# A change to a kernel

A Trainium2 kernel in raw Bass. Each change is traced through the code before it is run; then its result is given, and at the end why.

## The inputs

From the reference program:

~~~python
kernel_name = 'mk_lm_tower_d1_tok_ids768_r4_317f6e'
~~~

The reference program's inputs, by name, type and shape:

~~~text
x: int32 [16, 128]
mask_BS_i1_0: int32 [16, 128]
L0_tok_tok_table: float32 [30522, 192]
L0_tok_seg_table: float32 [2, 192]
L0_tok_pos_table: float32 [128, 192]
L0_tok_gamma: float32 [192]
L0_tok_beta: float32 [192]
L0_attn_qA: float32 [192, 48]
L0_attn_qB: float32 [48, 192]
L0_attn_kA: float32 [192, 48]
L0_attn_kB: float32 [48, 192]
L0_attn_vA: float32 [192, 48]
L0_attn_vB: float32 [48, 192]
L0_attn_o_w: float32 [192, 192]
L0_ffn_w_fc: float32 [768, 192]
L0_ffn_b_fc: float32 [768]
L0_ffn_w_proj: float32 [192, 768]
L0_ffn_b_proj: float32 [192]
L0_ffn_alpha_e: float32 [3]
L0_ffn_alpha_r: float32 [3]
~~~

## The kernel

This version passes the check below. Lines that stand in the diff are not repeated here, as marked.

~~~python
import concourse.bass as bass
from concourse import mybir
from contextlib import ExitStack
B, T, D = 16, 128, 192
HEADS, HD = 6, 32
RANK = 48
HID = 768
KH = D // 2
HPB = HEADS // 2
PB = 512
VW = HD + 1
GROUP = 4
NG = B // GROUP
GT = GROUP * T
HC = HID // 128
EPS = 1e-5
MASKED = -1e30
SCALE = float(HD) ** -0.5
# ... lines 19 to 26 stand in the diff
    fp32, bf16 = mybir.dt.float32, mybir.dt.bfloat16
    ALU, ACT, AX = mybir.AluOpType, mybir.ActivationFunctionType, mybir.AxisListType
    ctx = ExitStack()
    with ctx:
        def sb(name, shape, dt=fp32):
            return ctx.enter_context(nc.sbuf_tensor(name, shape, dt))
        def sem(name):
            return ctx.enter_context(nc.semaphore(name))
        ids_sb = sb("ids_sb", [T, B], mybir.dt.int32)
        seg_i = sb("seg_i", [T, B], mybir.dt.int32)
        seg_f = sb("seg_f", [T, B])
        seg_rows = sb("seg_rows", [T, 2 * D])
        seg_diff = sb("seg_diff", [T, D])
        pos_sb = sb("pos_sb", [T, D])
        gamma_sb = sb("gamma_sb", [T, D])
        beta_sb = sb("beta_sb", [T, D])
        projA = sb("projA", [RANK, 3 * D])
        projB = sb("projB", [RANK, 3 * D])
        wqkv = sb("wqkv", [KH, 2 * 3 * D])
        wo_sb = sb("wo_sb", [KH, 2 * D])
        fc_raw = sb("fc_raw", [KH, 2 * HID])
        w0 = sb("w0", [KH, 2 * HID])
        proj_raw = sb("proj_raw", [128, HC * D])
        w1 = sb("w1", [128, HC * D])
        bfc_sb = sb("bfc_sb", [128, HC])
        b0 = sb("b0", [128, HC])
        bproj_sb = sb("bproj_sb", [T, D])
        b1 = sb("b1", [T, D])
        alphas = sb("alphas", [NC9, 2])
        m_in_sb = sb("m_in_sb", [NC9, D])
        m_out_sb = sb("m_out_sb", [NC9, HID])
        mix = sb("mix", [NC9, D + 1])
        ones9 = sb("ones9", [NC9, T])
        cos_sb = sb("cos_sb", [T, HD])
        sin_sb = sb("sin_sb", [T, HD])
        ident = sb("ident", [128, 128])
        ident_b = sb("ident_b", [128, 128], bf16)
        causal = sb("causal", [128, T], bf16)
        half_neg = sb("half_neg", [T, 1])
        eps_sb = sb("eps_sb", [T, 1])
        H = sb("H", [T, B * D])
        seg_add = sb("seg_add", [T, D])
        emb_sum = sb("emb_sum", [T, D])
        bn = [sb(f"bn{k}", [T, 6]) for k in range(3)]
        mv = [sb(f"mv{k}", [T, 2]) for k in range(3)]
        ve = [sb(f"ve{k}", [T, 1]) for k in range(3)]
        rstd = [sb(f"rstd{k}", [T, 1]) for k in range(3)]
        x1 = sb("x1", [T, D])
        x1T = sb("x1T", [KH, 2 * T])
        cos_part = sb("cos_part", [T, 2 * D])
        sin_part = sb("sin_part", [T, 2 * D])
        qk = sb("qk", [T, 2 * D])
        qkT = sb("qkT", [KH, 4 * T])
        vaug = sb("vaug", [T, B * HEADS * VW])
        smax = sb("smax", [T, HEADS])
        nmax = sb("nmax", [T, HEADS])
        p = sb("p", [T, HEADS * T])
        pT = sb("pT", [T, HEADS * T])
        rsum = sb("rsum", [T, HEADS])
        o = sb("o", [T, D])
        oT = sb("oT", [KH, 2 * T])
        x2 = sb("x2", [T, D])
        x2T = sb("x2T", [KH, 2 * B * T])
        hT = sb("hT", [128, HC * GT])
        def pb(name, banks=1):
            return ctx.enter_context(nc.psum_tensor(name, [128, banks * PB], fp32))
        ps_qk, ps_v, ps_pv, ps_ow, ps_x = (pb(f"ps_{n}")[:, :] for n in ("qk", "v", "pv", "ow", "x"))
        ps_s = pb("ps_s", HPB)
        s_bank = [ps_s[:, j * PB:(j + 1) * PB] for j in range(HPB)]
        s_all = ps_s[:, :].rearrange("p (j n) -> p j n", j=HPB)[:, :, 0:2 * T]
        ps_w = [ps_qk, ps_v, *s_bank, ps_pv]
        ps_c = [ps_ow, ps_x]
        ps_h = [ps_x, *s_bank[:2]]
        ps_y = [ps_qk, ps_v, ps_pv, ps_ow]
        ids_in = sem("ids_in")
        emb_in = sem("emb_in")
        attn_in = sem("attn_in")
        rope_in = sem("rope_in")
        ffn_in = sem("ffn_in")
        tok_in = [sem(f"tok_in{b}") for b in range(B)]
        tok_rows = sem("tok_rows")
        pool_c = sem("pool_c")
        consts_done = sem("consts_done")
        seg_done = sem("seg_done")
        wqkv_ps = sem("wqkv_ps")
        wqkv_done = sem("wqkv_done")
        mix_done = sem("mix_done")
        coef_ps = sem("coef_ps")
        coef_used = sem("coef_used")
        emb_done = sem("emb_done")
        stats = [sem(f"stats{k}") for k in range(3)]
        rstd_done = [sem(f"rstd_done{k}") for k in range(3)]
        ve_done = [sem(f"ve_done{k}") for k in range(3)]
        bn_done = [sem(f"bn_done{k}") for k in range(3)]
        seg_added = sem("seg_added")
        emb_summed = sem("emb_summed")
        scaled = sem("scaled")
        h1_done = sem("h1_done")
        rope_parts = sem("rope_parts")
        smax_done = sem("smax_done")
        rsum_done = sem("rsum_done")
        norm0_done = sem("norm0_done")
        h0_done = sem("h0_done")
        x1_done = sem("x1_done")
        x1T_ps = sem("x1T_ps")
        x1T_done = sem("x1T_done")
        qk_ps = sem("qk_ps")
        v_ps = sem("v_ps")
        v_done = sem("v_done")
        qk_done = sem("qk_done")
        qkT_ps = sem("qkT_ps")
        qkT_done = sem("qkT_done")
        s_ps = sem("s_ps")
        max_done = sem("max_done")
        p_done = sem("p_done")
        pT_ps = sem("pT_ps")
        pT_done = sem("pT_done")
        pv_ps = sem("pv_ps")
        o_done = sem("o_done")
        oT_ps = sem("oT_ps")
        oT_done = sem("oT_done")
        ow_ps = sem("ow_ps")
        x2_done = sem("x2_done")
        x2T_ps = sem("x2T_ps")
        x2T_done = sem("x2T_done")
        res_done = sem("res_done")
        h_ps = sem("h_ps")
        h_done = sem("h_done")
        h_used = sem("h_used")
        y_done = sem("y_done")
        stored = sem("stored")
# ... lines 158 to 166 stand in the diff
                step(t)
        def wait_apart(eng, sem, count):
            if not isinstance(count, int):
                eng.wait_ge(sem, 1)
            eng.wait_ge(sem, count)
        def is_row(t, d):
            return not isinstance(t, int) or 0 <= t - d < B
        def later(t, d=0):
            return not isinstance(t, int) or t - d >= 1
        @block.sync
        def _(sp):
            sp.dma_start(ids_sb[:, :], ids).then_inc(ids_in, 16)
            sp.dma_start(seg_i[:, :], seg).then_inc(emb_in, 16)
            sp.dma_start(seg_rows[:, :], seg_table.partition_broadcast(T)).then_inc(emb_in, 16)
            sp.dma_start(pos_sb[:, :], pos_table).then_inc(emb_in, 16)
            sp.dma_start(gamma_sb[:, :], gamma.partition_broadcast(T)).then_inc(emb_in, 16)
            sp.dma_start(beta_sb[:, :], beta.partition_broadcast(T)).then_inc(emb_in, 16)
            sp.dma_start(cos_sb[:, :], rope_cos).then_inc(rope_in, 16)
            sp.dma_start(sin_sb[:, :], rope_sin).then_inc(rope_in, 16)
            for b in range(B):
                sp.wait_ge(tok_in[b], 16)
                sp.sem_inc(tok_rows, 1)
            with sp.Fori(0, NG) as g:
                sp.wait_ge(y_done, g * GROUP + GROUP)
                sp.dma_start(out[bass.ts(g, GROUP), :, :].rearrange("b t d -> t b d"),
                             H[:, bass.ts(g, GROUP * D)].rearrange("t (b d) -> t b d", d=D))\
                  .then_inc(stored, 16)
            sp.wait_ge(stored, 16 * NG)
# ... lines 195 to 204 stand in the diff
            pool.memset(vaug[:, :], 1.0).then_inc(pool_c, 1)
            pool.memset(half_neg[:, :], -0.5).then_inc(pool_c, 1)
            pool.memset(eps_sb[:, :], EPS).then_inc(pool_c, 1)
            pool.memset(ones9[:, :], 1.0).then_inc(pool_c, 1)
            pool.wait_ge(pool_c, 7)
            for m in (ident, ident_b):
                pool.affine_select(out=m[:, :], in_=m[:, :], compare_op=ALU.not_equal, fill=1.0, base=0,
                                   pattern=[[-1, 128]], channel_multiplier=1).then_inc(consts_done, 1)
            pool.affine_select(out=causal[:, :], in_=causal[:, :], compare_op=ALU.is_ge, fill=MASKED, base=0,
                               pattern=[[-1, T]], channel_multiplier=1).then_inc(consts_done, 1)
            pool.wait_ge(seg_done, 3)
            def inv_std(k, b):
                wait_apart(pool, stats[k], b + 1)
                pool.tensor_tensor(ve[k][:, :], mv[k][:, 1:2], eps_sb[:, :], ALU.add).then_inc(ve_done[k], 1)
                pool.wait_ge(ve_done[k], b + 1)
# ... lines 220 to 225 stand in the diff
                                       seg_f[:, bass.ds(b, 1)].to_broadcast([T, D]), ALU.mult)\
                        .then_inc(seg_added, 1)
                    wait_apart(pool, seg_added, b + 1)
                    pool.tensor_tensor(emb_sum[:, :], seg_add[:, :], pos_sb[:, :], ALU.add)\
                        .then_inc(emb_summed, 1)
# ... lines 231 to 250 stand in the diff
            act.dma_start(projB[:, :], qkvB).then_inc(attn_in, 16)
            act.dma_start(wo_sb[:, :].rearrange("p (c n) -> p c n", c=2),
                          o_w.rearrange("(c p) n -> p c n", p=KH)).then_inc(attn_in, 16)
            act.dma_start(alphas[:, 0:1], alpha_e).then_inc(ffn_in, 16)
            act.dma_start(alphas[:, 1:2], alpha_r).then_inc(ffn_in, 16)
            act.dma_start(m_in_sb[:, :], m_in).then_inc(ffn_in, 16)
            act.dma_start(m_out_sb[:, :], m_out).then_inc(ffn_in, 16)
            act.dma_start(fc_raw[:, :].rearrange("p (c n) -> p c n", c=2),
                          w_fc.rearrange("(c p) n -> p c n", p=KH)).then_inc(ffn_in, 16)
            act.dma_start(proj_raw[:, :].rearrange("p (c n) -> p c n", c=HC),
                          w_proj.rearrange("(c p) n -> p c n", p=128)).then_inc(ffn_in, 16)
            act.dma_start(bfc_sb[:, :], b_fc).then_inc(ffn_in, 16)
            act.dma_start(bproj_sb[:, :], b_proj.partition_broadcast(T)).then_inc(ffn_in, 16)
            for n in range(6):
                act.wait_ge(wqkv_ps, n + 1)
                c, j = n % 2, n // 2
                act.copy(wqkv[:, c * 3 * D + j * D:c * 3 * D + (j + 1) * D], ps_w[n][0:KH, 0:D])\
                   .then_inc(wqkv_done, 1)
# ... lines 269 to 303 stand in the diff
                if is_row(t, LAG_S):
                    b = t - LAG_S
                    act.wait_ge(max_done, b + 1)
                    if later(t, LAG_S):
                        act.wait_ge(pT_ps, b)
                    for h in range(HEADS):
                        e = act.activation(p[:, h * T:(h + 1) * T],
# ... lines 311 to 316 stand in the diff
                if later(g, 0):
                    act.wait_ge(h_used, (g - 1) * HC + m + 1)
                act.activation(hT[:, m * GT:(m + 1) * GT], ps_h[m % 3][:, :], ACT.Gelu_apprx_tanh,
                               bias=b0[:, m:m + 1]).then_inc(h_done, 1)
            for m in range(HC):
                gelu(0, m)
            with act.Fori(1, NG) as g:
                for m in range(HC):
                    gelu(g, m)
        @block.vector
        def _(dve):
            dve.wait_ge(emb_in, 5 * 16)
            dve.tensor_copy(seg_f[:, :], seg_i[:, :]).then_inc(seg_done, 1)
# ... lines 330 to 354 stand in the diff
                wait_apart(dve, bn_done[k], b + 1)
                dve.bn_aggr(mv[k][:, :], bn[k][:, :]).then_inc(stats[k], 1)
            def normalize(k, b, dst, x, done):
                dve.wait_ge(rstd_done[k], b + 1)
# ... lines 359 to 380 stand in the diff
                    sp3 = sin_part[:, :].rearrange("p (h e) -> p h e", e=HD)
                    half = HD // 2
                    dve.wait_ge(qk_ps, b + 1)
                    if later(t, 0):
                        dve.wait_ge(qk_done, b)
                    dve.tensor_tensor(cos_part[:, :].rearrange("p (h e) -> p h e", e=HD), q3,
                                      cos_sb[:, :].unsqueeze(1).to_broadcast([T, 2 * HEADS, HD]), ALU.mult)\
                       .then_inc(rope_parts, 1)
                    dve.tensor_tensor(sp3[:, :, 0:half], q3[:, :, half:HD],
                                      sin_sb[:, 0:half].unsqueeze(1).to_broadcast([T, 2 * HEADS, half]),
                                      ALU.mult).then_inc(rope_parts, 1)
                    dve.tensor_tensor(sp3[:, :, half:HD], q3[:, :, 0:half],
                                      sin_sb[:, half:HD].unsqueeze(1).to_broadcast([T, 2 * HEADS, half]),
                                      ALU.mult).then_inc(rope_parts, 1)
                    dve.wait_ge(rope_parts, 3 * b + 3)
                    if later(t, 0):
                        dve.wait_ge(qkT_ps, b)
                    dve.tensor_tensor(qk[:, :], cos_part[:, :], sin_part[:, :], ALU.add).then_inc(qk_done, 1)
                if is_row(t, LAG_S):
                    b = t - LAG_S
                    dve.wait_ge(s_ps, b + 1)
                    dve.tensor_reduce(smax[:, :].rearrange("p (j c) -> p j c", c=2),
                                      s_all.rearrange("p j (c k) -> p j c k", k=T), AX.X, ALU.max)\
                       .then_inc(smax_done, 1)
                    dve.wait_ge(smax_done, b + 1)
                    if later(t, LAG_S):
                        dve.wait_ge(p_done, b)
                    dve.tensor_scalar(nmax[:, :], smax[:, :], -SCALE, None, ALU.mult).then_inc(max_done, 1)
                if is_row(t, LAG_PV):
                    b = t - LAG_PV
                    pv3 = ps_pv[:, 0:HEADS * VW].rearrange("p (h e) -> p h e", e=VW)
                    dve.wait_ge(pv_ps, b + 1)
                    dve.reciprocal(rsum[:, :].unsqueeze(2), pv3[:, :, HD:VW]).then_inc(rsum_done, 1)
                    dve.wait_ge(rsum_done, b + 1)
                    if later(t, LAG_PV):
                        dve.wait_ge(oT_ps, b)
# ... lines 417 to 444 stand in the diff
        def _(pe):
            pe.wait_ge(attn_in, 3 * 16)
            for n in range(6):
# ... lines 448 to 528 stand in the diff
                    if later(t, LAG_S):
                        pe.wait_ge(pT_done, b)
                    for c in range(2):
                        for j in range(HPB):
                            pe.matmul(s_bank[j][:, c * T:(c + 1) * T], ident_b[:, :], causal[:, :],
                                      start=True, stop=False)
                        for j in range(HPB):
                            part = slice(j * HD, (j + 1) * HD)
                            mm = pe.matmul(s_bank[j][:, c * T:(c + 1) * T], qkT[part, c * T:(c + 1) * T],
# ... lines 538 to 543 stand in the diff
                    pe.wait_ge(v_done, b + 1)
                    if later(t, LAG_PV):
                        pe.wait_ge(oT_done, b)
                    for h in range(HEADS):
                        s = 2 * (h % HPB) + h // HPB
                        mm = pe.matmul(ps_pv[:, h * VW:(h + 1) * VW], pT[:, s * T:(s + 1) * T],
# ... lines 550 to 556 stand in the diff
                    pe.wait_ge(h_done, n - 2)
                for c in range(2):
                    mm = pe.matmul(ps_h[m % 3][:, :], w0[:, c * HID + m * 128:c * HID + (m + 1) * 128],
                                   x2T[:, bass.ds(g * GT + c * (B * T), GT)], start=(c == 0), stop=(c == 1))
                mm.then_inc(h_ps, 1)
            def result(g, m):
                pe.wait_ge(h_done, g * HC + m + 1)
                if m == 0 and later(g, 0):
                    pe.wait_ge(y_done, g * GROUP)
                for r in range(GROUP):
                    mm = pe.matmul(ps_y[r][:, 0:D], hT[:, m * GT + r * T:m * GT + (r + 1) * T],
                                   w1[:, m * D:(m + 1) * D], start=(m == 0), stop=(m == HC - 1))
                mm.then_inc(h_used, 1)
            for m in range(HC):
                hidden(0, m, m)
            def overlapped(g):
                for m in range(HC):
                    hidden(g + 1, m, (g + 1) * HC + m)
                    result(g, m)
            overlapped(0)
            with pe.Fori(1, NG - 1) as g:
                overlapped(g)
            for m in range(HC):
                result(NG - 1, m)
def kernel(**inputs):
    import numpy as np
    import concourse.bacc as bacc
    from concourse.bass_utils import run_bass_kernel_spmd
    a = {k: np.asarray(v) for k, v in inputs.items()}
    t = lambda k: a[k].T
    f = np.float32
    inv = f(1.0) / np.power(f(10000.0), np.arange(0, HD, 2, dtype=f) / f(HD))
    angle = np.outer(np.arange(T, dtype=f), inv).astype(f)
    cos, sin = np.cos(angle).astype(f), np.sin(angle).astype(f)
    arrays = {
        "ids": t("x"),
        "seg": t("mask_BS_i1_0"),
        "tok_table": a["L0_tok_tok_table"],
        "seg_table": a["L0_tok_seg_table"].reshape(-1),
        "pos_table": a["L0_tok_pos_table"][:T],
        "gamma": a["L0_tok_gamma"],
        "beta": a["L0_tok_beta"],
        "qkvA": np.concatenate([t("L0_attn_qA"), t("L0_attn_kA"), t("L0_attn_vA")], axis=1),
        "qkvB": np.concatenate([a["L0_attn_qB"], a["L0_attn_kB"], a["L0_attn_vB"]], axis=1),
        "o_w": a["L0_attn_o_w"],
        "w_fc": t("L0_ffn_w_fc"),
        "b_fc": a["L0_ffn_b_fc"].reshape(HC, 128).T,
        "w_proj": t("L0_ffn_w_proj"),
        "b_proj": a["L0_ffn_b_proj"],
        "alpha_e": np.repeat(a["L0_ffn_alpha_e"], len(RATIOS))[:, None],
        "alpha_r": np.tile(a["L0_ffn_alpha_r"], len(EMBEDS))[:, None],
        "m_in": np.array([[d < e for d in range(D)] for e in EMBEDS for _ in RATIOS], dtype=f),
        "m_out": np.array([[h < r * e for h in range(HID)] for e in EMBEDS for r in RATIOS], dtype=f),
        "rope_cos": np.concatenate([cos, cos], axis=1),
        "rope_sin": np.concatenate([-sin, sin], axis=1),
    }
    arrays = {k: np.ascontiguousarray(v) for k, v in arrays.items()}
    nc = bacc.Bacc("TRN2", target_bir_lowering=False, num_devices=1)
    args = [nc.dram_tensor(f"in_{k}", v.shape, mybir.dt.from_np(v.dtype), kind="ExternalInput").ap()
            for k, v in arrays.items()]
    out = nc.dram_tensor("out_0", (B, T, D), mybir.dt.float32, kind="ExternalOutput").ap()
    lm_layer(nc, *args, out)
    r = run_bass_kernel_spmd(nc, [{f"in_{k}": v for k, v in arrays.items()}], core_ids=[0])
    return r.results[0]["out_0"]
~~~

## The check

Each version is built for the chip and then run in the instruction-level simulator with its race detector on. The run must end, and the outputs must be finite and agree with the reference within bounds. A version can fail by a data race, a semaphore race, a deadlock, NaN or inf, wrong values, a read of memory that it has not written, or a refusal by the build. The simulator fills memory that was never written with NaN and refuses most reads of bytes that still belong to an earlier tile.

## Change 1, to the kernel above

~~~diff
--- before.py
+++ after.py
@@ -19,8 +19,10 @@
 EMBEDS, RATIOS = (96, 144, 192), (2, 3, 4)
 NC9 = len(EMBEDS) * len(RATIOS)
 LAG_S, LAG_PV, LAG_OW, LAG_X2 = 1, 2, 3, 4
-LEAD_EMB, LEAD_LN0, LEAD_LN1 = 3, 2, 1
+LEAD_EMB, LEAD_ST0, LEAD_LN0, LEAD_LN1 = 4, 3, 2, 1
 FIRST, LAST = -LEAD_EMB, B - 1 + LAG_X2
+COEF_STEPS = {0: range(0, 3), 1: range(3, 7), 2: range(7, 4 + HC + 1)}
+AHEAD = 3
 STEADY = (LAG_X2 + 1, B - LEAD_EMB)
 def lm_layer(nc, ids, seg, tok_table, seg_table, pos_table, gamma, beta, qkvA, qkvB, o_w,
              w_fc, b_fc, w_proj, b_proj, alpha_e, alpha_r, m_in, m_out, rope_cos, rope_sin, out):
@@ -158,9 +160,11 @@
         block = ctx.enter_context(nc.Block())
         def row(t, b):
             return t[:, bass.ts(b, D)]
-        def pipeline(eng, step):
+        def pipeline(eng, step, after=None):
             for t in range(FIRST, STEADY[0]):
                 step(t)
+                if after:
+                    after(t)
             with eng.Fori(STEADY[0], STEADY[1]) as t:
                 step(t)
             for t in range(STEADY[1], LAST + 1):
@@ -195,10 +199,12 @@
         @block.gpsimd
         def _(pool):
             pool.wait_ge(ids_in, 16)
-            for b in range(B):
+            def gather(b):
                 pool.indirect_dma_start(out=row(H, b), out_offset=None, in_=tok_table,
                                         in_offset=bass.IndirectOffsetOnAxis(ap=ids_sb[:, b:b + 1], axis=0))\
                     .then_inc(tok_in[b], 16)
+            for b in range(AHEAD):
+                gather(b)
             pool.memset(ident[:, :], 0.0).then_inc(pool_c, 1)
             pool.memset(ident_b[:, :], 0.0).then_inc(pool_c, 1)
             pool.memset(causal[:, :], 0.0).then_inc(pool_c, 1)
@@ -220,6 +226,14 @@
                 pool.tensor_tensor(rstd[k][:, :], ve[k][:, :], half_neg[:, :], ALU.pow)\
                     .then_inc(rstd_done[k], 1)
             def step(t):
+                if is_row(t, -LEAD_LN0):
+                    b = t + LEAD_LN0
+                    wait_apart(pool, norm0_done, b + 1)
+                    pool.tensor_tensor(row(H, b), row(H, b), gamma_sb[:, :], ALU.mult).then_inc(scaled, 1)
+                    wait_apart(pool, scaled, b + 1)
+                    pool.tensor_tensor(row(H, b), row(H, b), beta_sb[:, :], ALU.add).then_inc(h0_done, 1)
+                if is_row(t, -LEAD_ST0):
+                    inv_std(0, t + LEAD_ST0)
                 if is_row(t, -LEAD_EMB):
                     b = t + LEAD_EMB
                     pool.tensor_tensor(seg_add[:, :], seg_diff[:, :],
@@ -231,20 +245,19 @@
                     wait_apart(pool, emb_summed, b + 1)
                     pool.wait_ge(tok_rows, b + 1)
                     pool.tensor_tensor(row(H, b), row(H, b), emb_sum[:, :], ALU.add).then_inc(emb_done, 1)
-                    inv_std(0, b)
+                if is_row(t, LAG_OW):
+                    inv_std(2, t - LAG_OW)
                 if is_row(t, -LEAD_LN0):
-                    b = t + LEAD_LN0
-                    wait_apart(pool, norm0_done, b + 1)
-                    pool.tensor_tensor(row(H, b), row(H, b), gamma_sb[:, :], ALU.mult).then_inc(scaled, 1)
-                    wait_apart(pool, scaled, b + 1)
-                    pool.tensor_tensor(row(H, b), row(H, b), beta_sb[:, :], ALU.add).then_inc(h0_done, 1)
-                    inv_std(1, b)
-                if is_row(t, LAG_OW):
-                    b = t - LAG_OW
-                    inv_std(2, b)
-                    wait_apart(pool, x2_done, b + 1)
-                    pool.tensor_tensor(row(H, b), row(H, b), b1[:, :], ALU.add).then_inc(res_done, 1)
-            pipeline(pool, step)
+                    inv_std(1, t + LEAD_LN0)
+            def more_rows(t):
+                for b in range(AHEAD + (t - FIRST) * 2, min(AHEAD + (t - FIRST) * 2 + 2, B)):
+                    gather(b)
+            pipeline(pool, step, more_rows)
+            with pool.Fori(0, NG) as g:
+                wait_apart(pool, x2_done, g * GROUP + GROUP)
+                rows = H[:, bass.ts(g, GROUP * D)].rearrange("t (b d) -> t b d", d=D)
+                pool.tensor_tensor(rows, rows, b1[:, :].unsqueeze(1).to_broadcast([T, GROUP, D]), ALU.add)\
+                    .then_inc(res_done, 1)
         @block.scalar
         def _(act):
             act.dma_start(projA[:, :], qkvA).then_inc(attn_in, 16)
@@ -269,35 +282,6 @@
             def step(t):
                 if is_row(t, 0):
                     b = t
-                    act.wait_ge(x1T_ps, b + 1)
-                    if later(t, 0):
-                        act.wait_ge(v_ps, b)
-                    act.copy(x1T[:, :], ps_v[0:KH, 0:2 * T]).then_inc(x1T_done, 1)
-                if is_row(t, LAG_S):
-                    b = t - LAG_S
-                    act.wait_ge(qkT_ps, b + 1)
-                    if later(t, LAG_S):
-                        act.wait_ge(s_ps, b)
-                    act.copy(qkT[:, :], ps_qk[0:KH, 0:4 * T]).then_inc(qkT_done, 1)
-                if is_row(t, LAG_OW):
-                    b = t - LAG_OW
-                    act.wait_ge(oT_ps, b + 1)
-                    if later(t, LAG_OW):
-                        act.wait_ge(ow_ps, b)
-                    act.copy(oT[:, :], ps_pv[0:KH, 0:2 * T]).then_inc(oT_done, 1)
-                if is_row(t, LAG_X2):
-                    b = t - LAG_X2
-                    act.wait_ge(x2T_ps, b + 1)
-                    act.copy(x2T[:, :].rearrange("p (c n) -> p c n", c=2)[:, :, bass.ts(b, T)],
-                             ps_ow[0:KH, 0:2 * T].rearrange("p (c n) -> p c n", c=2)).then_inc(x2T_done, 1)
-                if is_row(t, LAG_PV):
-                    b = t - LAG_PV
-                    act.wait_ge(pT_ps, b + 1)
-                    if later(t, LAG_PV):
-                        act.wait_ge(pv_ps, b)
-                    act.copy(pT[:, :].rearrange("p (j n) -> p j n", j=HPB), s_all).then_inc(pT_done, 1)
-                if is_row(t, 0):
-                    b = t
                     act.wait_ge(v_ps, b + 1)
                     act.copy(vaug[:, bass.ts(b, HEADS * VW)].rearrange("p (h e) -> p h e", e=VW)[:, :, 0:HD],
                              ps_v[:, 0:D].rearrange("p (h e) -> p h e", e=HD)).then_inc(v_done, 1)
@@ -311,6 +295,35 @@
                                            s_bank[h // 2][:, (h % 2) * T:(h % 2 + 1) * T],
                                            ACT.Exp, bias=nmax[:, h:h + 1], scale=SCALE)
                     e.then_inc(p_done, 1)
+                if is_row(t, -LEAD_LN1):
+                    b = t + LEAD_LN1
+                    act.wait_ge(x1T_ps, b + 1)
+                    if later(t, -LEAD_LN1):
+                        act.wait_ge(qk_ps, b)
+                    act.copy(x1T[:, :], ps_v[0:KH, 0:2 * T]).then_inc(x1T_done, 1)
+                if is_row(t, 0):
+                    b = t
+                    act.wait_ge(qkT_ps, b + 1)
+                    if later(t):
+                        act.wait_ge(s_ps, b)
+                    act.copy(qkT[:, :], ps_qk[0:KH, 0:4 * T]).then_inc(qkT_done, 1)
+                if is_row(t, LAG_S):
+                    b = t - LAG_S
+                    act.wait_ge(pT_ps, b + 1)
+                    if later(t, LAG_S):
+                        act.wait_ge(pv_ps, b)
+                    act.copy(pT[:, :].rearrange("p (j n) -> p j n", j=HPB), s_all).then_inc(pT_done, 1)
+                if is_row(t, LAG_PV):
+                    b = t - LAG_PV
+                    act.wait_ge(oT_ps, b + 1)
+                    if later(t, LAG_PV):
+                        act.wait_ge(ow_ps, b)
+                    act.copy(oT[:, :], ps_pv[0:KH, 0:2 * T]).then_inc(oT_done, 1)
+                if is_row(t, LAG_X2):
+                    b = t - LAG_X2
+                    act.wait_ge(x2T_ps, b + 1)
+                    act.copy(x2T[:, :].rearrange("p (c n) -> p c n", c=2)[:, :, bass.ts(b, T)],
+                             ps_ow[0:KH, 0:2 * T].rearrange("p (c n) -> p c n", c=2)).then_inc(x2T_done, 1)
             pipeline(act, step)
             def gelu(g, m):
                 act.wait_ge(h_ps, g * HC + m + 1)
@@ -330,25 +343,6 @@
             dve.tensor_tensor(pos_sb[:, :], pos_sb[:, :], seg_rows[:, 0:D], ALU.add).then_inc(seg_done, 1)
             dve.tensor_tensor(seg_diff[:, :], seg_rows[:, D:2 * D], seg_rows[:, 0:D], ALU.subtract)\
                .then_inc(seg_done, 1)
-            dve.wait_ge(ffn_in, 8 * 16)
-            dve.tensor_scalar(mix[:, 0:D], m_in_sb[:, :], alphas[:, 0:1], alphas[:, 1:2], ALU.mult, ALU.mult)\
-               .then_inc(mix_done, 1)
-            dve.tensor_tensor(mix[:, D:D + 1], alphas[:, 0:1], alphas[:, 1:2], ALU.mult).then_inc(mix_done, 1)
-            for n in range(4):
-                dve.wait_ge(coef_ps, n + 1)
-                k, w = n, HID // 2
-                dve.tensor_tensor(w0[:, k * w:(k + 1) * w], fc_raw[:, k * w:(k + 1) * w],
-                                  ps_c[n % 2][0:KH, 0:w], ALU.mult).then_inc(coef_used, 1)
-            for m in range(HC):
-                n = 4 + m
-                dve.wait_ge(coef_ps, n + 1)
-                dve.tensor_tensor(w1[:, m * D:(m + 1) * D], proj_raw[:, m * D:(m + 1) * D],
-                                  ps_c[n % 2][:, 0:D], ALU.mult)
-                dve.tensor_tensor(b0[:, m:m + 1], bfc_sb[:, m:m + 1], ps_c[n % 2][:, D:D + 1], ALU.mult)\
-                   .then_inc(coef_used, 1)
-            n = 4 + HC
-            dve.wait_ge(coef_ps, n + 1)
-            dve.tensor_tensor(b1[:, :], bproj_sb[:, :], ps_c[n % 2][:, 0:D], ALU.mult).then_inc(coef_used, 1)
             dve.wait_ge(rope_in, 2 * 16)
             def layer_stats(k, b, x):
                 dve.bn_stats(bn[k][:, :], x).then_inc(bn_done[k], 1)
@@ -359,22 +353,25 @@
                 dve.tensor_scalar(dst, x, mv[k][:, 0:1], rstd[k][:, 0:1], ALU.subtract, ALU.mult)\
                    .then_inc(done, 1)
             def step(t):
+                if is_row(t, -LEAD_LN0):
+                    b = t + LEAD_LN0
+                    normalize(0, b, row(H, b), row(H, b), norm0_done)
+                if is_row(t, LAG_X2):
+                    b = t - LAG_X2
+                    if later(t, LAG_X2):
+                        dve.wait_ge(x2T_ps, b)
+                    normalize(2, b, x2[:, :], row(H, b), x2_done)
                 if is_row(t, -LEAD_LN1):
                     b = t + LEAD_LN1
                     if later(t, -LEAD_LN1):
                         dve.wait_ge(x1T_ps, b)
                     normalize(1, b, x1[:, :], row(H, b), x1_done)
-                if is_row(t, -LEAD_LN0):
-                    b = t + LEAD_LN0
-                    normalize(0, b, row(H, b), row(H, b), norm0_done)
-                if is_row(t, LAG_OW):
-                    b = t - LAG_OW
-                    dve.wait_ge(ow_ps, b + 1)
-                    dve.tensor_tensor(row(H, b), row(H, b), ps_ow[:, 0:D], ALU.add).then_inc(h1_done, 1)
-                    wait_apart(dve, h1_done, b + 1)
-                    if later(t, LAG_OW):
-                        dve.wait_ge(x2_done, b)
-                    layer_stats(2, b, row(H, b))
+                if is_row(t, -LEAD_ST0):
+                    b = t + LEAD_ST0
+                    wait_apart(dve, emb_done, b + 1)
+                    if later(t, -LEAD_ST0):
+                        dve.wait_ge(norm0_done, b)
+                    layer_stats(0, b, row(H, b))
                 if is_row(t, 0):
                     b = t
                     q3 = ps_qk[:, 0:2 * D].rearrange("p (h e) -> p h e", e=HD)
@@ -417,28 +414,48 @@
                     dve.tensor_tensor(o[:, :].rearrange("p (h e) -> p h e", e=HD), pv3[:, :, 0:HD],
                                       rsum[:, :].unsqueeze(2).to_broadcast([T, HEADS, HD]), ALU.mult)\
                        .then_inc(o_done, 1)
-                if is_row(t, -LEAD_EMB):
-                    b = t + LEAD_EMB
-                    wait_apart(dve, emb_done, b + 1)
-                    if later(t, -LEAD_EMB):
-                        dve.wait_ge(norm0_done, b)
-                    layer_stats(0, b, row(H, b))
+                if is_row(t, LAG_OW):
+                    b = t - LAG_OW
+                    dve.wait_ge(ow_ps, b + 1)
+                    dve.tensor_tensor(row(H, b), row(H, b), ps_ow[:, 0:D], ALU.add).then_inc(h1_done, 1)
+                    wait_apart(dve, h1_done, b + 1)
+                    if later(t, LAG_OW):
+                        dve.wait_ge(x2_done, b)
+                    layer_stats(2, b, row(H, b))
                 if is_row(t, -LEAD_LN0):
                     b = t + LEAD_LN0
                     wait_apart(dve, h0_done, b + 1)
                     if later(t, -LEAD_LN0):
                         dve.wait_ge(x1_done, b)
                     layer_stats(1, b, row(H, b))
-                if is_row(t, LAG_OW):
-                    b = t - LAG_OW
-                    if later(t, LAG_OW):
-                        dve.wait_ge(x2T_ps, b)
-                    normalize(2, b, x2[:, :], row(H, b), x2_done)
-            pipeline(dve, step)
+            def mix_weights(t):
+                if t == FIRST:
+                    dve.wait_ge(ffn_in, 8 * 16)
+                    dve.tensor_scalar(mix[:, 0:D], m_in_sb[:, :], alphas[:, 0:1], alphas[:, 1:2],
+                                      ALU.mult, ALU.mult).then_inc(mix_done, 1)
+                    dve.tensor_tensor(mix[:, D:D + 1], alphas[:, 0:1], alphas[:, 1:2], ALU.mult)\
+                       .then_inc(mix_done, 1)
+                for n in COEF_STEPS.get(t, ()):
+                    dve.wait_ge(coef_ps, n + 1)
+                    src = ps_c[n % 2]
+                    if n < 4:
+                        w = slice(n * HID // 2, (n + 1) * HID // 2)
+                        dve.tensor_tensor(w0[:, w], fc_raw[:, w], src[0:KH, 0:HID // 2], ALU.mult)\
+                           .then_inc(coef_used, 1)
+                    elif n < 4 + HC:
+                        m = n - 4
+                        w = slice(m * D, (m + 1) * D)
+                        dve.tensor_tensor(w1[:, w], proj_raw[:, w], src[:, 0:D], ALU.mult)
+                        dve.tensor_tensor(b0[:, m:m + 1], bfc_sb[:, m:m + 1], src[:, D:D + 1], ALU.mult)\
+                           .then_inc(coef_used, 1)
+                    else:
+                        dve.tensor_tensor(b1[:, :], bproj_sb[:, :], src[:, 0:D], ALU.mult)\
+                           .then_inc(coef_used, 1)
+            pipeline(dve, step, mix_weights)
             with dve.Fori(0, NG) as g:
                 dve.wait_ge(h_used, g * HC + HC)
+                dve.wait_ge(res_done, g + 1)
                 for r in range(GROUP):
-                    dve.wait_ge(res_done, g * GROUP + r + 1)
                     x = H[:, bass.ds(g * (GROUP * D) + r * D, D)]
                     dve.tensor_tensor(x, x, ps_y[r][:, 0:D], ALU.add).then_inc(y_done, 1)
         @block.tensor
@@ -448,81 +465,22 @@
                 c, j = n % 2, n // 2
                 pe.matmul(ps_w[n][0:KH, 0:D], projA[:, j * D + c * KH:j * D + (c + 1) * KH],
                           projB[:, j * D:(j + 1) * D], start=True, stop=True).then_inc(wqkv_ps, 1)
-            pe.wait_ge(mix_done, 2)
             pe.wait_ge(consts_done, 3)
-            w = HID // 2
-            for n in range(4 + HC + 1):
-                if n >= 2:
-                    pe.wait_ge(coef_used, n - 1)
-                dst = ps_c[n % 2]
-                if n < 4:
-                    c, k = n // 2, n % 2
-                    mm = pe.matmul(dst[0:KH, 0:w], mix[:, c * KH:(c + 1) * KH], m_out_sb[:, k * w:(k + 1) * w],
-                                   start=True, stop=True)
-                elif n < 4 + HC:
-                    m = n - 4
-                    mm = pe.matmul(dst[:, 0:D + 1], m_out_sb[:, m * 128:(m + 1) * 128], mix[:, :],
-                                   start=True, stop=True)
-                else:
-                    mm = pe.matmul(dst[:, 0:D], ones9[:, :], mix[:, 0:D], start=True, stop=True)
-                mm.then_inc(coef_ps, 1)
             pe.wait_ge(wqkv_done, 6)
             def step(t):
                 if is_row(t, 0):
                     b = t
-                    pe.wait_ge(x1_done, b + 1)
-                    if later(t, 0):
-                        pe.wait_ge(v_done, b)
+                    pe.wait_ge(x1T_done, b + 1)
                     for c in range(2):
-                        mm = pe.transpose(ps_v[0:KH, c * T:(c + 1) * T], x1[:, c * KH:(c + 1) * KH], ident[:, :])
-                    mm.then_inc(x1T_ps, 1)
-                if is_row(t, LAG_S):
-                    b = t - LAG_S
-                    pe.wait_ge(qk_done, b + 1)
-                    for c in range(4):
-                        mm = pe.transpose(ps_qk[0:KH, c * T:(c + 1) * T], qk[:, c * KH:(c + 1) * KH], ident[:, :])
-                    mm.then_inc(qkT_ps, 1)
-                if is_row(t, LAG_OW):
-                    b = t - LAG_OW
-                    pe.wait_ge(o_done, b + 1)
-                    for c in range(2):
-                        mm = pe.transpose(ps_pv[0:KH, c * T:(c + 1) * T], o[:, c * KH:(c + 1) * KH], ident[:, :])
-                    mm.then_inc(oT_ps, 1)
-                if is_row(t, LAG_X2):
-                    b = t - LAG_X2
-                    pe.wait_ge(x2_done, b + 1)
-                    for c in range(2):
-                        mm = pe.transpose(ps_ow[0:KH, c * T:(c + 1) * T], x2[:, c * KH:(c + 1) * KH], ident[:, :])
-                    mm.then_inc(x2T_ps, 1)
-                if is_row(t, LAG_PV):
-                    b = t - LAG_PV
-                    pe.wait_ge(p_done, b + 1)
-                    for h in range(HEADS):
-                        mm = pe.transpose(s_bank[h // 2][:, (h % 2) * T:(h % 2 + 1) * T],
-                                          p[:, h * T:(h + 1) * T], ident[:, :])
-                    mm.then_inc(pT_ps, 1)
-                if is_row(t, LAG_OW):
-                    b = t - LAG_OW
-                    pe.wait_ge(oT_done, b + 1)
-                    if later(t, LAG_OW):
-                        pe.wait_ge(x2T_done, b)
-                    for c in range(2):
-                        mm = pe.matmul(ps_ow[:, 0:D], oT[:, c * T:(c + 1) * T], wo_sb[:, c * D:(c + 1) * D],
-                                       start=(c == 0), stop=(c == 1))
-                    mm.then_inc(ow_ps, 1)
-                if is_row(t, 0):
-                    b = t
-                    pe.wait_ge(x1T_done, b + 1)
+                        mm = pe.matmul(ps_v[:, 0:D], x1T[:, c * T:(c + 1) * T],
+                                       wqkv[:, c * 3 * D + 2 * D:(c + 1) * 3 * D], start=(c == 0), stop=(c == 1))
+                    mm.then_inc(v_ps, 1)
                     if later(t, 0):
                         pe.wait_ge(qkT_done, b)
                     for c in range(2):
                         mm = pe.matmul(ps_qk[:, 0:2 * D], x1T[:, c * T:(c + 1) * T],
                                        wqkv[:, c * 3 * D:c * 3 * D + 2 * D], start=(c == 0), stop=(c == 1))
                     mm.then_inc(qk_ps, 1)
-                    for c in range(2):
-                        mm = pe.matmul(ps_v[:, 0:D], x1T[:, c * T:(c + 1) * T],
-                                       wqkv[:, c * 3 * D + 2 * D:(c + 1) * 3 * D], start=(c == 0), stop=(c == 1))
-                    mm.then_inc(v_ps, 1)
                 if is_row(t, LAG_S):
                     b = t - LAG_S
                     pe.wait_ge(qkT_done, b + 1)
@@ -538,6 +496,17 @@
                                            qkT[part, (2 + c) * T:(3 + c) * T], start=False,
                                            stop=True)
                     mm.then_inc(s_ps, 1)
+                if is_row(t, LAG_OW):
+                    b = t - LAG_OW
+                    pe.wait_ge(oT_done, b + 1)
+                    if later(t, LAG_X2):
+                        pe.wait_ge(x2T_done, b - 1)
+                    elif later(t, LAG_OW):
+                        pe.wait_ge(h1_done, b)
+                    for c in range(2):
+                        mm = pe.matmul(ps_ow[:, 0:D], oT[:, c * T:(c + 1) * T], wo_sb[:, c * D:(c + 1) * D],
+                                       start=(c == 0), stop=(c == 1))
+                    mm.then_inc(ow_ps, 1)
                 if is_row(t, LAG_PV):
                     b = t - LAG_PV
                     pe.wait_ge(pT_done, b + 1)
@@ -550,7 +519,63 @@
                                        vaug[:, bass.ds(b * (HEADS * VW) + h * VW, VW)], start=True, stop=True,
                                        skip_group_check=True)
                     mm.then_inc(pv_ps, 1)
-            pipeline(pe, step)
+                if is_row(t, 0):
+                    b = t
+                    pe.wait_ge(qk_done, b + 1)
+                    for c in range(4):
+                        mm = pe.transpose(ps_qk[0:KH, c * T:(c + 1) * T], qk[:, c * KH:(c + 1) * KH], ident[:, :])
+                    mm.then_inc(qkT_ps, 1)
+                if is_row(t, -LEAD_LN1):
+                    b = t + LEAD_LN1
+                    pe.wait_ge(x1_done, b + 1)
+                    if later(t, -LEAD_LN1):
+                        pe.wait_ge(v_done, b)
+                    for c in range(2):
+                        mm = pe.transpose(ps_v[0:KH, c * T:(c + 1) * T], x1[:, c * KH:(c + 1) * KH], ident[:, :])
+                    mm.then_inc(x1T_ps, 1)
+                if is_row(t, LAG_PV):
+                    b = t - LAG_PV
+                    pe.wait_ge(o_done, b + 1)
+                    for c in range(2):
+                        mm = pe.transpose(ps_pv[0:KH, c * T:(c + 1) * T], o[:, c * KH:(c + 1) * KH], ident[:, :])
+                    mm.then_inc(oT_ps, 1)
+                if is_row(t, LAG_X2):
+                    b = t - LAG_X2
+                    pe.wait_ge(x2_done, b + 1)
+                    if not isinstance(b, int) or b + 1 < B:
+                        pe.wait_ge(h1_done, b + 2)
+                    else:
+                        pe.wait_ge(x2T_done, b)
+                    for c in range(2):
+                        mm = pe.transpose(ps_ow[0:KH, c * T:(c + 1) * T], x2[:, c * KH:(c + 1) * KH], ident[:, :])
+                    mm.then_inc(x2T_ps, 1)
+                if is_row(t, LAG_S):
+                    b = t - LAG_S
+                    pe.wait_ge(p_done, b + 1)
+                    for h in range(HEADS):
+                        mm = pe.transpose(s_bank[h // 2][:, (h % 2) * T:(h % 2 + 1) * T],
+                                          p[:, h * T:(h + 1) * T], ident[:, :])
+                    mm.then_inc(pT_ps, 1)
+            def coefficients(t):
+                for n in COEF_STEPS.get(t, ()):
+                    pe.wait_ge(mix_done, 2)
+                    if n >= 2:
+                        pe.wait_ge(coef_used, n - 1)
+                    dst = ps_c[n % 2]
+                    if n < 4:
+                        c, k, w = n // 2, n % 2, HID // 2
+                        mm = pe.matmul(dst[0:KH, 0:w], mix[:, c * KH:(c + 1) * KH],
+                                       m_out_sb[:, k * w:(k + 1) * w], start=True, stop=True)
+                    elif n < 4 + HC:
+                        m = n - 4
+                        mm = pe.matmul(dst[:, 0:D + 1], m_out_sb[:, m * 128:(m + 1) * 128], mix[:, :],
+                                       start=True, stop=True)
+                    else:
+                        mm = pe.matmul(dst[:, 0:D], ones9[:, :], mix[:, 0:D], start=True, stop=True)
+                    mm.then_inc(coef_ps, 1)
+                if t == LAG_OW - 1:
+                    pe.wait_ge(coef_used, 4 + HC + 1)
+            pipeline(pe, step, coefficients)
             pe.wait_ge(x2T_done, B)
             def hidden(g, m, n):
                 if not isinstance(n, int) or n >= 3:
~~~

### Trace

1. Inventory, in diff order.
 - Constants: `LEAD_EMB` 4, new `LEAD_ST0` 3, `FIRST` -4, `LAST` 19, `STEADY` (5, 12), `COEF_STEPS`, `AHEAD`.
 - `pipeline` gains `after(t)`, run only for t = -4..4.
 - Pool: three gathers up front, the rest in `more_rows`; step order changed; the `b1` add moves to a loop over groups; `res_done` now counts groups.
 - ACT: six copies reordered; x1T one step earlier, with qkT, pT and oT also moved a step.
 - DVE: weight mixing moves to `mix_weights`; norms and stats reordered; the last loop waits `res_done` g+1.
 - PE: coefficient matmuls move to `coefficients`; transposes move after the matmuls; ps_ow gets new waits on `h1_done` and `x2T_done`.

2. Do the steady indices stay in range? For t = 5..11, EMB rows are 9..15, ST0 8..14, X2 1..7. The static tail t = 12..19 goes through `0 <= t - d < B`. Every row is covered once: EMB has static rows 0..8, then 9..15.

3. Is each row gathered once, in time? `AHEAD + (t - FIRST) * 2` gives 3,4 at t=-4; 5,6 at -3; 11,12 at 0; 13,14 at 1; 15 at 2; nothing at 3 and 4. Row 3 is needed at t=-1, row 15 at t=11. The reader has `pool.wait_ge(tok_rows, b + 1)`, fed by SP after the full 16 of `tok_in[b]`. Each DMA has its own semaphore, so no partial count can satisfy the wait.

4. Pool scratch. Without `inv_std(0, b)` straight after the embedding, does emb_sum get rewritten while the last add reads it? Step t+1 first runs `inv_std(0, t + LEAD_ST0)`, which is the same row b, and waits stats[0] b+1. DVE gave that after `wait_apart(dve, emb_done, b + 1)`. The add is complete by then. For rstd[0], stats of row b follow `dve.wait_ge(norm0_done, b)`, so row b-1's rstd has been read. Stats 1 and 2 have the same guards through x1_done and x2_done.

5. Counts those guards need at step t: V4 wants norm0_done t+3, supplied by normalize of row t+2 at the top of the step. Stats 1 wants x1_done t+2, supplied by row t+1 above it. Stats 2 wants x2_done t-3, supplied by row t-4 above it. All three are earlier on DVE itself.

6. x1T and ps_v. ACT writes x1T row t+1 after `qk_ps` t+1, row t's qk matmul. The v matmul now precedes it on PE, and matmuls complete in program order, so both reads are over. PE transposes x1 row t+1 into ps_v after `v_done` t+1, the vaug copy of row t. The v matmul follows `x1T_done`. Row 0 enters at t=-1 with no predecessor except the weight products, closed by `pe.wait_ge(wqkv_done, 6)`.

7. ps_qk and qkT. The qk matmul waits qkT_done b; the transpose waits qk_done b+1, after all rope reads. ACT rewrites qkT after s_ps b, which PE signals for row t-1 before this step's transpose. Closed.

8. s banks, p, pT. Scores of row t-1 wait pT_done t-1 (copied at step t-1). Exp follows max_done, and the transposes follow p_done. The p rewrite waits pT_ps b; the pT rewrite waits pv_ps b, whose PV matmul is earlier in the same step.

9. ps_pv, o, oT. PV of row t-2 waits oT_done t-2, copied at step t-1. The o transpose waits o_done. The oT rewrite waits ow_ps t-2, which is row t-3's matmul in this step, before the o transpose.

10. ps_ow is the riskiest bank: matmul, DVE add, transpose, ACT copy.
 - t=3: row 0 matmul. Coefficients used this bank; at t=2 `pe.wait_ge(coef_used, 4 + HC + 1)` is 11, all uses.
 - t=4: row 1 matmul waits h1_done 1. Then the x2 transpose of row 0 waits h1_done 2, so DVE has read row 1.
 - t=5: row 2 matmul waits x2T_done 1; transpose of row 1 waits h1_done 3.
 - t=18: matmul row 15 waits x2T_done 14, transpose of row 14 waits h1_done 16.
 - t=19: `pe.wait_ge(x2T_done, b)` is 15, so ACT has copied row 14.
 No two engines can be in the bank unordered. The Trainium skill's PSUM page says a collision is per bank and quadrant, so these bank-wide waits suffice.

11. Coefficients. Ranges 0-2, 3-6, 7-10 cover 11. PE at n waits coef_used n-1, two back, matching `n % 2`. DVE waits coef_ps n+1. ffn_in has eight DMAs: two alphas, two masks, two weights, two biases, so 8*16 is exact. Both engines run `after` at the same t. Slices: w0 ends at 4*384 = 1536, w1 at 6*192 = 1152. ACT reads b0 only after h_ps, which PE raises after the coef_used 11 wait.

12. Deadlock, middle step t. PE: v and qk matmuls, scores, OW and PV need ACT copies from t-1 (OW the oT copy of t-1, x2T of t-1). DVE needs Pool's rstd from t-1, then rope from qk_ps, max from s_ps, o from pv_ps, h1 from ow_ps. PE's transposes then need qk_done, x1_done, o_done, x2_done and h1_done, none of which waits on a later PE item. ACT: vaug, exp (max_done), then x1T, qkT, pT, oT, x2T; PE's last item needs p_done only, raised before ACT waits on any transpose of this step. DVE's stats 1 needs h0_done, which Pool raises first thing after norm0_done. Pool's rstd 0, 2, 1 follow stats 0, 2, 1 in DVE's order. No cycle. At t=0..2 each side begins its part of the coefficient exchange only after it has finished its own step t, and neither side's step t needs the other's exchange at t.

13. Correction to step 12: OW of row t-3 needs oT_done t-2, whose copy ran at step t-1 as row (t-1)-2. The number agrees.

14. Residual. `wait_apart(pool, x2_done, g * GROUP + GROUP)` means rows 4g..4g+3 were normalised; DVE's reads and h1 writes are over. b1 was written at t=2, before the first x2_done at t=4 on DVE's FIFO queue. The `[T, GROUP, D]` operands lie in SBUF with one partition dimension, legal for Pool. DVE adds only after `res_done` g+1; the sole incrementer is this loop, one per group.

15. FFN banks. Hidden starts after x2T_done 16; s banks and ps_qk, ps_v and ps_pv were last read by earlier ACT copies or by DVE reads already awaited. ps_x was released by coef_used 11.

16. No fault found. The riskiest new access is the x2 transpose into ps_ow beside DVE's residual add, closed by `pe.wait_ge(h1_done, b + 2)`. The remaining risk is how the race detector or builder handles the new dynamic waits. The forecast is that the version passes.

Verdict before the run: it passes the check (chance of passing: 87 in 100).

### Result

The version passed the check.

## Why change 1 passed

A near version failed with a data race:

~~~text
PsumBankConflict: PSUM bank conflict (core 0): PE WRITE(ps_ow) and the earlier DVE READ(ps_ow) both use PSUM bank 3, partitions 0-31, and nothing orders them: the earlier instruction is DVE instruction #84 and engine PE is only synchronized with DVE instructions through #83.
Prior Instruction I-999 : DVE TensorTensor wait:S[ow_ps]>=1 out=[dt.float32@H_set:[[3072, 128], [1, 192]]] in=[dt.float32@H_set:[[3072, 128], [1, 192]], dt.float32@ps_ow_set:[[512, 128], [1, 192]]] op=AluOpType.add  update:S[h1_done]++1
[cut]
~~~

From that version to this one:

~~~diff
--- before.py
+++ after.py
@@ -502,4 +502,6 @@
                     if later(t, LAG_X2):
                         pe.wait_ge(x2T_done, b - 1)
+                    elif later(t, LAG_OW):
+                        pe.wait_ge(h1_done, b)
                     for c in range(2):
                         mm = pe.matmul(ps_ow[:, 0:D], oT[:, c * T:(c + 1) * T], wo_sb[:, c * D:(c + 1) * D],
~~~

The tightest place is `ps_ow`, shared by the output matmul, DVE's residual add, the x2 transpose and ACT's copy. From t=5 a row b matmul waits `pe.wait_ge(x2T_done, b - 1)`. That suffices because the transpose of row b-2 had already waited `h1_done` b. At t=4, row 1's matmul has no earlier x2 transpose, so only `pe.wait_ge(h1_done, b)` with b=1 orders it after DVE's add of row 0.

The near version lacks that `elif`. Its message names a DVE `TensorTensor` with `wait:S[ow_ps]>=1`, which is row 0's add. The PE write is likely row 1's matmul. `oT_done` 2 reaches back only to `o_done` 2. DVE issues that multiply for row 1 just before row 0's add, which fits "only synchronized with DVE instructions through #83" against #84.

The rule comes from the message: accesses by two engines to one bank and the same partitions must be ordered. The Trainium skill's PSUM page agrees per bank and quadrant, and says the chip raises `PSUM_COLLISION` instead of stalling. The near version on a chip: not run.

The other end is closed too: at t=19 there is no further h1 value, and `pe.wait_ge(x2T_done, b)` with b=15 covers the copy of row 14.

The trace in hindsight. The forecast was right. Step 10 decided it: its line "row 1 matmul waits h1_done 1" is exactly the wait that the near version lacks. Step 10 left one link unsaid for the middle trips: `x2T_done` b-1 also covers DVE's add of row b-1, through the earlier transpose's wait on `h1_done` b. Step 14 rests b1's order on DVE's queue alone; a firmer chain is printed, since PE waits `coef_used` 11 before any `ow_ps`, and `x2_done` depends on `ow_ps`. Step 16 named the x2 transpose as riskiest, while the near failure falls on the first unguarded matmul. The pass settles the doubt left there about dynamic waits, for the checker.

To carry over. When a pipeline reorders the users of one PSUM bank, check the first trips separately: a steady wait that orders a reader only through another stage protects nothing before that stage has run once.
